# A change to a kernel

A Trainium2 kernel in raw Bass. Each change is traced through the code before it is run; then its result is given, and at the end why.

## The inputs

The reference program's inputs, by name, type and shape:

~~~text
L0_attn_a_x: float32 [4, 512, 128]
L0_attn_a_W: float32 [400, 128]
L0_attn_b_Wi: float32 [128, 128]
L0_attn_b_Wf: float32 [128, 128]
L0_attn_b_Wg: float32 [128, 128]
L0_attn_b_conv_i: float32 [128, 4]
L0_attn_b_conv_f: float32 [128, 4]
L0_attn_b_g_norm_weight: float32 [128]
L0_attn_b_Wo: float32 [128, 128]
L0_ffn_gate_w: float32 [8, 128]
L0_ffn_expert_bias: float32 [8]
L0_ffn_w1: float32 [8, 128, 352]
L0_ffn_w2: float32 [8, 352, 128]
L0_ffn_w3: float32 [8, 128, 352]
~~~

## The kernel

This version passes the check below. Parts that the changes do not touch are left out, as marked.

~~~python
from contextlib import ExitStack
import concourse.bass as bass
from concourse import mybir
F32 = mybir.dt.float32
BF16 = mybir.dt.bfloat16
I32 = mybir.dt.int32
U32 = mybir.dt.uint32
ALU = mybir.AluOpType
ACT = mybir.ActivationFunctionType
AX = mybir.AxisListType
ADD, SUB, MUL = ALU.add, ALU.subtract, ALU.mult
P = 128
B, T, C = 4, 512, 128
NT = B * T // P
TB = T // P
H, HS = 16, 8
VW = HS + 1
GH = 4
NG = H // GH
GROUPS = B * NG
NE, HID = 8, 352
HC = [(0, 128), (128, 128), (256, 96)]
HP = P * len(HC)
TOPK = 2
HT = NT // 2
JOBS = 23
ALL = 4 * JOBS
ROWS, OUTS = 12, 8
LN_EPS = 1e-5
LOG_EPS = 1e-7
CONV_K = 4
NEG = -1e30
OFF = [(i, j) for i in range(1, TB) for j in range(i)]
PAIR = {ij: n for n, ij in enumerate(OFF + [(j, j) for j in range(TB)])}
NOFF = len(OFF)
UNITS = 10
PAIRS = UNITS // 2
def unit_plan():
    plan = []
    for r in range(0, GH, 2):
        plan += [("diag", r), ("far", r), ("diag", r + 1), ("far", r + 1), ("mid", r)]
    return plan
PLAN = unit_plan()
def block_at(r, i, j):
    if i == j:
        return PLAN.index(("diag", r)), P * j
    if j == 1:
        return PLAN.index(("mid", r - r % 2)), 256 * (r % 2) + P * (i - 2)
    u = PLAN.index(("far", r))
    return (u, P * (i - 1)) if j == 0 else (u, 384)
def build(nc, x, W, Wi, Wf, Wg, conv_i, conv_f, gnw, Wo, gate_w, ebias, w1, w2, w3, out):
    x_rows = x.rearrange("b (t p) c -> p (b t) c", p=P)
    out_rows = out.rearrange("b (t p) c -> p (b t) c", p=P)
    xs_d = [nc.dram_tensor(f"scaled_rows{m}", [HT * TOPK * P, C], F32, kind="Internal").ap() for m in range(4)]
    parts_d = nc.dram_tensor("parts", [2, 2, H, 5, HS, T], BF16, kind="Internal").ap()
    gates_d = nc.dram_tensor("gates", [B, 2, 3, H, T], BF16, kind="Internal").ap()
    yr_d = [nc.dram_tensor(f"token_out{m}", [(HT * TOPK + JOBS) * P, C], F32, kind="Internal").ap() for m in range(4)]
    with ExitStack() as ctx:
        def sb(name, shape, dt=F32):
            return ctx.enter_context(nc.sbuf_tensor(name, shape, dt))
        def sem(name):
            return ctx.enter_context(nc.semaphore(name))
        ps = ctx.enter_context(nc.psum_tensor("ps", [P, 8, 512], F32))
        ident = sb("ident", [P, P])
        identb = sb("identb", [P, P], BF16)
# ... lines 66 to 69 left out
        negmask = sb("negmask", [P, TB, P], BF16)
# ... lines 71 to 81 left out
        WT = sb("WT", [P, 3 * C + H])
# ... lines 83 to 93 left out
        s_const = sem("s_const")
# ... lines 95 to 97 left out
        s_dve = sem("s_dve")
# ... lines 99 to 105 left out
        s_xT = sem("s_xT")
        s_out = sem("s_out")
        count = {"dve": 0, "act": 0, "pool": 0}
        own = {"dve": (nc.vector, s_dve), "act": (nc.scalar, s_act), "pool": (nc.gpsimd, s_pool)}
        def link(ins, who="dve"):
            count[who] += 1
            engine, done = own[who]
            ins.then_inc(done, 1)
            engine.wait_ge(done, count[who])
        def bc(ap, shape):
            return ap.to_broadcast(shape)
        NORMS = [(1, 0), (1, 1), (1, 2), (1, 3), (2, 0), (2, 1), (3, 0), (3, 1), (2, 2), (2, 3), (3, 2), (3, 3)]
        def norm_number(n, b):
            return b if n == 0 else B + NORMS.index((n, b))
        def batch(b):
            return slice(TB * b, TB * b + TB)
        def norm_stats_half(hf):
            v = nc.vector
            t = slice(HT * hf, HT * hf + HT)
            for i in range(HT * hf, HT * hf + HT):
                ins = v.bn_stats(st6[:, i, :], xt[:, i, :])
            link(ins)
            for i in range(HT * hf, HT * hf + HT):
                ins = v.bn_aggr(mv[:, i, :], st6[:, i, :])
            link(ins)
            v.tensor_scalar(lnv[:, t], mv[:, t, 1], LN_EPS, None, ADD).then_inc(s_var, 1)
        def norm_root_half(hf):
            g = nc.gpsimd
            t = slice(HT * hf, HT * hf + HT)
            g.wait_ge(s_var, hf + 1)
            g.tensor_tensor(lnr[:, t], lnv[:, t], mhalf[:, :], ALU.pow).then_inc(s_std, 1)
        def norm_apply_half(hf):
            v = nc.vector
            v.wait_ge(s_std, hf + 1)
            for i in range(HT * hf, HT * hf + HT):
                v.tensor_scalar(xh[:, i, :], xt[:, i, :], mv[:, i, 0:1], lnr[:, i:i + 1], SUB, MUL).then_inc(s_norm, 1)
        def by_scalar(n, b):
            return n == 1 and b < 3
        def norm_stats(n, b):
            norm_sums(n, b)
            norm_moments(n, b)
        def norm_sums(n, b):
            v = nc.vector
            if n == 1:
                v.wait_ge(s_xa, b + 1)
            if n == 2:
                v.wait_ge(s_xm, b + 1)
            if n == 3:
                v.wait_ge(s_xr, TB * (b + 1))
            for i in range(TB * b, TB * b + TB):
                ins = v.bn_stats(st6[:, i, :], xt[:, i, :])
            link(ins)
        def norm_moments(n, b):
            v = nc.vector
            for i in range(TB * b, TB * b + TB):
                ins = v.bn_aggr(mv[:, i, :], st6[:, i, :])
            link(ins)
            if by_scalar(n, b):
                link(v.tensor_scalar(mneg[:, batch(b)], mv[:, batch(b), 0], -1.0, None, MUL))
            v.tensor_scalar(lnv[:, batch(b)], mv[:, batch(b), 1], LN_EPS, None, ADD).then_inc(s_var, 1)
        def norm_root(n, b):
            g = nc.gpsimd
            g.wait_ge(s_var, 2 + NORMS.index((n, b)) + 1)
            ins = g.tensor_tensor(lnr[:, batch(b)], lnv[:, batch(b)], mhalf[:, 0:TB], ALU.pow)
            if by_scalar(n, b):
                link(ins, who="pool")
                ins = g.tensor_tensor(shift[:, batch(b)], mneg[:, batch(b)], lnr[:, batch(b)], MUL)
            ins.then_inc(s_std, 1)
        def norm_apply(n, b):
            v = nc.vector
            v.wait_ge(s_xTp, norm_number(n - 1, b) + 1)
            v.wait_ge(s_std, 2 + NORMS.index((n, b)) + 1)
            for i in range(TB * b, TB * b + TB):
                v.tensor_scalar(xh[:, i, :], xt[:, i, :], mv[:, i, 0:1], lnr[:, i:i + 1], SUB, MUL).then_inc(s_norm, 1)
        def norm_scalar(b, k):
            a = nc.scalar
            a.wait_ge(s_xTp, norm_number(0, b) + 1)
            a.wait_ge(s_std, 2 + NORMS.index((1, b)) + 1)
            for i in range(TB * b + 2 * k, TB * b + 2 * k + 2):
                a.activation(xh[:, i, :], xt[:, i, :], ACT.Identity, bias=shift[:, i:i + 1], scale=lnr[:, i:i + 1]).then_inc(s_nact, 1)
        def turn_tensor(n, b, bank):
            pe = nc.tensor
            if by_scalar(n, b):
                pe.wait_ge(s_nact, TB * (b + 1))
            else:
                pe.wait_ge(s_norm, TB * (norm_number(n, b) + 1 - (0 if n == 0 else 3)))
            for k in range(TB):
                ins = pe.transpose(ps[:, bank, P * k:P * k + P], xh[:, TB * b + k, :], ident[:, :])
            ins.then_inc(s_xTp, 1)
        def turn_scalar(n, b, bank):
            a = nc.scalar
            a.wait_ge(s_xTp, norm_number(n, b) + 1)
            stored = {1: hf_of(b), 2: 1 + hf_of(b), 3: 1 + hf_of(b)}.get(n, 0)
            if stored:
                a.wait_ge(s_xs, 32 * stored)
            a.activation(xT[:, 512 * b:512 * b + 512], ps[:, bank, :], ACT.Copy).then_inc(s_xT, 1)
        def hf_of(b):
            return b // 2
# ... lines 204 to 244 left out
        def gate_keys(G, r):
            own, n = slice(96, 102), T // 2
            free = xh[own, (2 + G % 2) * TB:(3 + G % 2) * TB, :].rearrange("p i c -> p (i c)")
            other = (WT[own, 0:n], keys[own, :]) if G % 2 else (tiled[own, 8 * C:8 * C + n], tiled[own, 8 * C + n:12 * C])
            return (free[:, 0:n], free[:, n:2 * n], *other)[r].bitcast(BF16)
        w2s = room2[:, 0:NE * len(HC) * C].rearrange("p (e k c) -> p e k c", e=NE, k=len(HC))
        att = ctx.enter_context(ExitStack())
        def asb(name, shape, dt=F32):
            return att.enter_context(nc.sbuf_tensor(name, shape, dt))
        keys = asb("keys", [P, T // 2])
        QS = asb("QS", [102, 2, 8, T], BF16)
        KS = asb("KS", [102, 2, 8, T], BF16)
        PP = asb("PP", [P, 2, UNITS, 512])
# ... lines 258 to 270 left out
        A = asb("A", [P, 3, 1024])
# ... lines 272 to 274 left out
        E = asb("E", [P, 4, 512])
        G3 = E[:, 0, 0:3 * TB * H].bitcast(BF16).rearrange("p (b i k h) -> p b i k h", b=2, i=TB, k=3)
        OT = asb("OT", [P, 7, P])
        tmp = asb("tmp", [P, 3, GH, VW])
        YS = asb("YS", [P, TB, H, VW])
# ... lines 280 to 304 left out
        s_keys = [sem("s_keys0"), sem("s_keys1")]
# ... lines 306 to 318 left out
        BK_S, BK_D, BK_OFF, BK_DIA, BK_T = 0, 4, 5, 6, 7
        NCONST = 17
        PARTS = 9
        STACKS = 16 * 7
        STORES = 16 * 9
        def proj_sync():
            sp = nc.sync
            for b in range(B):
                sp.dma_start(xt[:, TB * b:TB * b + TB, :], x_rows[:, TB * b:TB * b + TB, :]).then_inc(s_x, 16)
            sp.dma_start(Wrows[:, :, :], W[0:3 * C, :].rearrange("(n p) c -> p n c", p=P)).then_inc(s_w, 16)
            sp.dma_start(Wgr[:, :], W[3 * C:3 * C + H, :]).then_inc(s_w, 16)
            sp.dma_start(gwr[:, :], gate_w).then_inc(s_w, 16)
            sp.dma_start(ebt[:, :], ebias.partition_broadcast(P)).then_inc(s_eb, 16)
        def fill_sync():
            sp = nc.sync
            sp.wait_ge(s_const, 4)
            for t in (QS, KS):
                rows96 = t[72:96].rearrange("p s h t -> p (s h t)").bitcast(F32).rearrange("p (n c) -> p n c", c=C)
                sp.dma_start(rows96, bc(zeros[0:24, :].unsqueeze(1), [24, rows96.shape[1], C])).then_inc(s_fill, 16)
            wide = KS[96:102].rearrange("p s h t -> p (s h t)").bitcast(F32).rearrange("p (n c) -> p n c", c=C)
            sp.dma_start(wide, bc(zeros[0:6, :].unsqueeze(1), [6, wide.shape[1], C])).then_inc(s_fill, 16)
            gates = QS[96:102].rearrange("p s h (n c) -> p (s h n) c", c=P)
            sp.dma_start(gates, bc(onesb[0:6, :].unsqueeze(1), [6, gates.shape[1], P])).then_inc(s_fill, 16)
        def keys_sync(G):
            sp, b = nc.sync, G // NG
            if G < 2:
                sp.wait_ge(s_vzp, 3 + G)
                for r in range(GH):
                    gates = gate_keys(G, r)[0:3].rearrange("p (n c) -> p n c", c=P)
                    sp.dma_start(gates, bc(onesb[0:3, :].unsqueeze(1), [3, gates.shape[1], P])).then_inc(s_keys[G], 16)
            else:
                sp.wait_ge(s_D, GH * (G - 1))
            for r in range(GH):
                sp.dma_start(gate_keys(G, r)[3:6], gates_d[b, 1, :, GH * (G % NG) + r, :]).then_inc(s_keys[G % 2], 16)
        def stack_sync(n):
# ... lines 354 to 365 left out
            if n >= 2:
                sp.wait_ge(s_S, PAIRS * 2 * (n - 1))
                sp.wait_ge(s_D, 8 * (n - 1))
            heads = slice(8 * half, 8 * half + 8)
# ... lines 370 to 379 left out
            def part1(t, v):
                link(g.memset(t[:], v), who="pool")
            def triangle(t, op, fill, base, pattern, cm):
                g.affine_select(out=t[:], in_=t[:], compare_op=op, fill=fill, base=base,
                                pattern=pattern, channel_multiplier=cm).then_inc(s_const, 1)
# ... lines 385 to 414 left out
        def bound_pool(hf):
            g = nc.gpsimd
            g.wait_ge(s_mx, 4 * (hf + 1))
            b2 = slice(2 * hf, 2 * hf + 2)
            g.partition_all_reduce(mxa[:, b2, :].rearrange("p b n -> p (b n)"), mx[:, b2, :].rearrange("p b n -> p (b n)"),
                                   P, bass.bass_isa.ReduceOp.max).then_inc(s_mxa, 1)
        def weights_tensor():
            pe = nc.tensor
            pe.wait_ge(s_const, 1)
            pe.wait_ge(s_w, 48)
            for n in range(3):
                pe.transpose(ps[:, 7, P * n:P * n + P], Wrows[:, n, :], ident[:, :])
            pe.transpose(ps[:, 7, 3 * P:3 * P + H], Wgr[:, :], ident[0:H, 0:H])
            pe.transpose(ps[:, 7, 3 * P + H:3 * P + H + NE], gwr[:, :], ident[0:NE, 0:NE]).then_inc(s_wT, 1)
        def turn_first_tensor(b):
            if b >= 2:
                nc.tensor.wait_ge(s_xT, b - 1)
            turn_tensor(0, b, b % 2)
        def proj_tensor(b):
            pe = nc.tensor
            pe.wait_ge(s_xT, b + 1)
            if b == 0:
                pe.wait_ge(s_wTc, 2)
# ... lines 438 to 488 left out
        def gates_scalar(hf):
            a = nc.scalar
            t = slice(HT * hf, HT * hf + HT)
            a.wait_ge(s_vz, 4 * (hf + 1))
            link(a.activation(az[:, t], z[:, t], ACT.Abs), who="act")
            link(a.activation(az[:, t], az[:, t], ACT.Exp, scale=-1.0), who="act")
            a.activation(az[:, t], az[:, t], ACT.Ln, bias=1.0).then_inc(s_l, 1)
        def decays_scalar(hf):
            a = nc.scalar
            b2 = slice(2 * hf, 2 * hf + 2)
            a.wait_ge(s_dif, hf + 1)
            a.activation(dec[:, b2], dec[:, b2], ACT.Exp).then_inc(s_exp, 1)
            a.activation(rowf[:, b2, 1:TB, :], rowf[:, b2, 1:TB, :], ACT.Exp).then_inc(s_exp, 1)
        def gates_vector(hf):
# ... lines 503 to 505 left out
            v.wait_ge(s_l, hf + 1)
            v.scalar_tensor_tensor(lg[:, t], z[:, t], 0.0, az[:, t], ALU.min, SUB).then_inc(s_lg, 1)
            v.wait_ge(s_gp, hf + 1)
            own, whole = (ps[:, 6, o:o + HT * H].rearrange("p (b t h) -> p b t h", b=2, t=TB) for o in (0, HT * H))
# ... lines 510 to 527 left out
        def gate_rows_vector(b):
            v = nc.vector
            v.wait_ge(s_gTp, b + 1)
            v.tensor_copy(gk[:, b, 0, :], ps[0:3 * H, 7, :]).then_inc(s_gT, 1)
            v.wait_ge(s_gT, b + 1)
            v.tensor_scalar(gk[:, b, 1, :], gk[:, b, 0, :], -1.0, None, MUL).then_inc(s_gpart, 1)
        def bound_vector(hf):
            v = nc.vector
            for b in range(2 * hf, 2 * hf + 2):
                for n in range(2):
                    v.wait_ge(s_qk, 2 * b + n + 1)
                    v.tensor_reduce(mx[:, b, n:n + 1], qk[:, n, b, :], AX.X, ALU.max, apply_absolute_value=True).then_inc(s_mx, 1)
        def bound_scale_vector(hf):
            v = nc.vector
            b2 = slice(2 * hf, 2 * hf + 2)
            v.wait_ge(s_mxa, hf + 1)
            link(v.tensor_scalar(mxa[:, b2, :], mxa[:, b2, :], 1e-8, None, MUL))
            link(v.tensor_tensor(fs[:, b2], mxa[:, b2, 0], mxa[:, b2, 1], MUL))
            link(v.tensor_scalar(fs[:, b2], fs[:, b2], 1e-20, 1e30, ALU.max, ALU.min))
            link(v.reciprocal(fs[:, b2], fs[:, b2]))
            link(v.tensor_scalar(fs[:, b2], fs[:, b2], 1.25, 1.0, MUL, ALU.min))
            v.tensor_scalar(feps[:, b2], fs[:, b2], LOG_EPS, None, MUL).then_inc(s_fs, 1)
        def parts_vector(b, step):
            v = nc.vector
            pt = part[:, b % 2]
            done = PARTS * b
            n = (step - 1) % 2
            if step == 0:
                if b >= 2:
                    v.wait_ge(s_store, STORES * (b - 1))
                v.tensor_scalar(qk[:, 0, b, :], qk[:, 0, b, :], fs[:, b:b + 1], None, MUL).then_inc(s_part, 1)
            elif step <= 2:
                v.wait_ge(s_part, done + 1)
                v.tensor_copy(pt[:, n, 0, :], qk[:, n, b, :]).then_inc(s_part, 1)
            elif step <= 4:
                v.wait_ge(s_part, done + 3)
                v.tensor_tensor(rest[:, n, :], qk[:, n, b, :], pt[:, n, 0, :], SUB).then_inc(s_part, 1)
            elif step <= 6:
                v.wait_ge(s_part, done + 5)
                v.tensor_copy(pt[:, n, 1, :], rest[:, n, :]).then_inc(s_part, 1)
            else:
                v.wait_ge(s_part, done + 7)
                v.tensor_tensor(pt[:, n, 2, :], rest[:, n, :], pt[:, n, 1, :], SUB).then_inc(s_part, 1)
        def parts_scalar(b, step):
            a = nc.scalar
            n, k = (step - 1) % 2, step // 5
            a.wait_ge(s_part, PARTS * b + (5 if k else 1))
            a.activation(part[:, b % 2, n, k, :], rest[:, n, :] if k else qk[:, n, b, :], ACT.Copy).then_inc(s_part, 1)
        def decayed_pool(b, n):
            g = nc.gpsimd
            if n == 0:
                g.wait_ge(s_exp, 2 * (b // 2) + 2)
                g.wait_ge(s_vz, 2 * b + 2)
                if b >= 2:
                    g.wait_ge(s_pv, 2 * NG * (b - 1))
            j = OFF[n][1]
            g.tensor_tensor(vp[:, b % 2, n, :, :], va[:, TB * b + j, :, :],
                            bc(dec[:, b, n, :].unsqueeze(2), [P, H, VW]), MUL).then_inc(s_vp, 1)
        AT_OFF, AT_DIA = PAIRS + 3, PAIRS + 4
        AT_TAKE_OFF, AT_TAKE_DIA = PAIRS + 2, PAIRS + 3
        AT_TURN_OFF, AT_TURN_DIA = 2 * PAIRS + 1, 2 * PAIRS + 2
        LAST = PAIRS * (GROUPS + 1) + 4
        AT_NORMAL = (8, 9, 10)
        def at(U, offset, stage):
            G, n = divmod(U - offset, PAIRS)
            if 0 <= G < GROUPS and n == 0:
                stage(G)
        def heads_of(p):
            return [PLAN[u][1] for u in (2 * p, 2 * p + 1) if PLAN[u][0] == "diag"]
        def scores_tensor(G, p):
            pe = nc.tensor
            b, g = divmod(G, NG)
            n, half = 2 * b + g // 2, g % 2
            slot = n % 2
            U = PAIRS * G + p
            if p == 0 and half == 0:
                pe.wait_ge(s_stack[slot], STACKS * (b + 1))
            if p == 0:
                pe.wait_ge(s_keys[G % 2], 16 * GH * (G // 2 + 2))
            if U >= 2:
                pe.wait_ge(s_A, U - 1)
            for u in (2 * p, 2 * p + 1):
                kind, r = PLAN[u]
                bank = ps[:, BK_S + 2 * (U % 2) + u % 2, :]
                def block(col, width, r, j, t0):
                    h = 4 * half + r
                    return pe.matmul(bank[:, col:col + width], KS[:, slot, h, P * j:P * j + P],
                                     QS[:, slot, h, t0:t0 + width], start=True, stop=True)
                if kind == "diag":
                    for j in range(TB):
                        ins = block(P * j, P, r, j, P * j)
                elif kind == "far":
                    block(0, 384, r, 0, P)
                    ins = block(384, P, r, 2, 3 * P)
                else:
                    block(0, 256, r, 1, 2 * P)
                    ins = block(256, 256, r + 1, 1, 2 * P)
            ins.then_inc(s_S, 1)
            for r in heads_of(p):
                hh = GH * G + r
                if hh:
                    pe.wait_ge(s_E, hh)
                h = 4 * half + r
                dst = ps[:, BK_D, :]
                for j in range(TB):
                    pe.matmul(dst[:, P * j:P * j + P], gate_keys(G, r)[:, P * j:P * j + P], QS[96:102, slot, h, P * j:P * j + P],
                              start=(j == 0), stop=False, skip_group_check=True)
                pe.matmul(dst, identb[:, :], negmask[:, :, :].rearrange("p j t -> p (j t)"), start=False, stop=True,
                          skip_group_check=True).then_inc(s_D, 1)
        def off_sums_tensor(G):
            pe = nc.tensor
            b, g = divmod(G, NG)
            pe.wait_ge(s_vp, NOFF * (b + 1))
            pe.wait_ge(s_Q, PAIRS * (G + 1))
            if G:
                pe.wait_ge(s_Y, 2 * G - 1)
            for n, (i, j) in enumerate(OFF):
                for r in range(GH):
                    u, col = block_at(r, i, j)
                    ins = pe.matmul(ps[32 * r:32 * r + VW, BK_OFF, P * i:P * i + P], vp[:, b % 2, n, GH * g + r, :],
                                    PP[:, G % 2, u, col:col + P], start=(n == 0), stop=False, skip_group_check=True)
            ins.then_inc(s_pv, 1)
        def diagonal_sums_tensor(G):
            pe = nc.tensor
            b, g = divmod(G, NG)
            pe.wait_ge(s_PD, GH * (G + 1))
            if G:
                pe.wait_ge(s_Y, 2 * G)
            for j in range(TB):
                for r in range(GH):
                    u, col = block_at(r, j, j)
                    ins = pe.matmul(ps[32 * r:32 * r + VW, BK_DIA, P * j:P * j + P], va[:, TB * b + j, GH * g + r, :],
                                    PP[:, G % 2, u, col:col + P], start=(j == 0), stop=False, skip_group_check=True)
            ins.then_inc(s_pv, 1)
        def turn_sums_tensor(G, part2):
            pe = nc.tensor
            pe.wait_ge(s_Od if part2 else s_Oo, G + 1)
            bank = BK_DIA if part2 else BK_OFF
            for k in range(4) if part2 else range(3):
                ins = pe.transpose(ps[:, bank, P * k:P * k + P], OT[:, (3 if part2 else 0) + k, :], ident[:, :])
            ins.then_inc(s_OT, 1)
        def heads_tensor():
            pe = nc.tensor
            pe.wait_ge(s_gT, B)
            pe.wait_ge(s_vz, 2 * B)
# ... lines 673 to 675 left out
            for U in range(LAST):
                if U < PAIRS * GROUPS:
                    scores_tensor(*divmod(U, PAIRS))
                at(U, AT_OFF, off_sums_tensor)
                at(U, AT_DIA, diagonal_sums_tensor)
# ... lines 681 to 685 left out
        def heads_vector():
# ... lines 687 to 690 left out
            for U in range(LAST):
                if U < PAIRS * GROUPS:
# ... lines 693 to 696 left out
                    v.tensor_scalar(A[:, U % 3, :].bitcast(I32), ps[:, bank:bank + 2, :].rearrange("p k t -> p (k t)").bitcast(I32),
                                    0x7fffffff, None, ALU.bitwise_and).then_inc(s_A, 1)
                at(U, AT_TURN_OFF, lambda G: combine_vector(G, False))
                at(U, AT_TURN_DIA, lambda G: combine_vector(G, True))
# ... lines 701 to 724 left out
        def normal_vector(b, n):
            v = nc.vector
            if n == 0:
                link(v.reciprocal(rn[:, :, :], YS[:, :, :, HS]))
            if n == 1:
                link(v.tensor_tensor(YS[:, :, :, 0:HS], YS[:, :, :, 0:HS], bc(rn[:, :, :].unsqueeze(3), [P, TB, H, HS]), MUL))
            if n == 2:
                xb = xt[:, TB * b:TB * b + TB, :].rearrange("p t (h d) -> p t h d", h=H)
                v.tensor_tensor(xb, xb, YS[:, :, :, 0:HS], ADD).then_inc(s_xa, 1)
                v.wait_ge(s_xa, b + 1)
        def square_scalar(G, p):
            a = nc.scalar
            U = PAIRS * G + p
            a.wait_ge(s_A, U + 1)
            if G >= 2 and p == 0:
                a.wait_ge(s_pv, 2 * (G - 1))
            a.activation(PP[:, G % 2, 2 * p:2 * p + 2, :].rearrange("p k t -> p (k t)"), A[:, U % 3, :], ACT.Square,
                         bias=feps[:, G // NG:G // NG + 1]).then_inc(s_Q, 1)
        def gate_scalar(G, r):
            a = nc.scalar
            hh = GH * G + r
            a.wait_ge(s_D, hh + 1)
            if hh >= 4:
                a.wait_ge(s_PD, hh - 3)
            a.activation(E[:, hh % 4, :], ps[:, BK_D, :], ACT.Exp).then_inc(s_E, 1)
        def take_sums_scalar(G, diagonal):
            a = nc.scalar
            a.wait_ge(s_pv, 2 * G + 1 + diagonal)
            if G:
                a.wait_ge(s_OT, 2 * G - 1 + diagonal)
            if diagonal:
                a.activation(OT[:, 3:7, :].rearrange("p k t -> p (k t)"), ps[:, BK_DIA, :], ACT.Copy).then_inc(s_Od, 1)
            else:
                a.activation(OT[:, 0:3, :].rearrange("p k t -> p (k t)"), ps[:, BK_OFF, P:512], ACT.Copy).then_inc(s_Oo, 1)
# ... lines 759 to 776 left out
        def heads_pool():
            g = nc.gpsimd
            for G in range(GROUPS):
                for r in range(GH):
                    u = PLAN.index(("diag", r))
                    hh = GH * G + r
                    g.wait_ge(s_E, hh + 1)
                    g.wait_ge(s_Q, PAIRS * G + u // 2 + 1)
                    w = PP[:, G % 2, u, :]
                    g.tensor_tensor(w, w, E[:, hh % 4, :], MUL).then_inc(s_PD, 1)
# ... lines 787 to 813 left out
        s_rd = sem("s_rd")
# ... lines 815 to 817 left out
        s_rk = sem("s_rk")
# ... lines 819 to 825 left out
        s_id = sem("s_id")
# ... lines 827 to 830 left out
        s_AB = sem("s_AB")
# ... lines 832 to 856 left out
        BK_A, BK_B, BK_R, BK_Y, BK_F, BK_I, BK_X = 0, 1, 3, 4, 5, 6, 7
        TAIL = [81, 83, 85, 87]
        IN_HEADS = {'sums0': 31, 'moments0': 32, 'apply0': (34, 35), 'turn0': 37, 'sums1': 51, 'moments1': 52, 'apply1': (54, 55),
# ... lines 860 to 863 left out
        FIRST_FETCH = 58
        ROOTS_IN_HEADS = {26: 0, 42: 1, 59: 2}
        IN_FIRST = {'stats': 4, 'apply': 5, 'turn': 6, 'logits': 7, 'softmax': 8, 'exp': 8, 'top': 9, 'first': 10, 'second': 11,
                    'ranks': 12, 'weigh': 12, 'scale': (12, 13), 'slots': 13, 'spread': 14, 'lanes': (15, 16), 'number': 17,
                    'ids': 17, 'experts': 18, 'taps': 19}
        def later(first, scale):
            at = {'add x': (0, 1), 'stats x': (1, 2), 'apply x': (2, 3), 'turn x': (3, 4), 'project': (4, 6), 'taps': (4, 6),
                  'conv f': (4, 7), 'tanh': (5, 8), 'conv i': (5, 8), 'gate': (5, 8), 'silu': (6, 9), 'recur': (6, 9),
                  'squares': (7, 10), 'finish': (8, 10), 'means': (8, 10), 'out': (10, 11),
                  'stats y': (10, 12), 'apply y': (11, 13), 'turn y': (12, 14),
                  'logits': 15, 'softmax': 15, 'exp': 15, 'top': 16, 'first': 16, 'second': 17, 'ranks': 18, 'weigh': 17,
                  'scale': scale, 'slots': 18, 'spread': 19, 'lanes': (19, 20), 'number': 20, 'ids': 20, 'experts': 20,
                  'root x': (-2, -1), 'rms': (6, 8), 'root y': (8, 10)}
            return {k: tuple(n + first for n in slots) if type(slots) is tuple else slots + first for k, slots in at.items()}
        IN_LATER = {1: later(3, (17, 18)), 2: later(1, (18, 19))}
        LAST_SLOT = {0: JOBS, 1: 24, 2: JOBS, 3: JOBS}
        ADDS_IN_LAST = (4, 5)
        X_USES = [("turn", 1, 0), ("turn", 1, 1), ("logits", 0), ("ranks", 0), ("number", 0), ("turn", 1, 2), ("turn", 1, 3),
# ... lines 882 to 885 left out
        def bank_x_tensor(*which):
# ... lines 887 to 890 left out
            if kind == "turn":
                nc.tensor.wait_ge(s_xT, norm_number(*X_USES[n - 1][1:]) + 1)
            elif kind == "gate":
                nc.tensor.wait_ge(s_sg, k + 1)
            elif kind == "means":
                nc.tensor.wait_ge(s_ms, k + 1)
            else:
                nc.tensor.wait_ge({"logits": s_rd, "ranks": s_rk, "number": s_id}[kind], k + 1)
        def turn_x_tensor(n, b):
            bank_x_tensor("turn", n, b)
            turn_tensor(n, b, BK_X)
        def weights_sync():
            sp = nc.sync
            sp.wait_ge(s_part, PARTS * B)
            sp.wait_ge(s_store, STORES * B)
            sp.dma_start(w13[:, :, 0, 0:HID], w1.rearrange("e c h -> c e h")).then_inc(s_ww, 16)
            sp.dma_start(w13[:, :, 1, 0:HID], w3.rearrange("e c h -> c e h")).then_inc(s_ww, 16)
            for k, (h0, hw) in enumerate(HC):
                sp.dma_start(w2s[0:hw, :, k, :], w2[:, h0:h0 + hw, :].rearrange("e p c -> p e c")).then_inc(s_ww, 16)
        def prepare_tensor(m, stage):
            pe = nc.tensor
            n, hf = 1 + 2 * (m // 2), m % 2
            if stage == "logits":
                pe.wait_ge(s_xT, norm_number(n, 2 * hf + 1) + 1)
                bank_x_tensor("logits", m)
                for i in range(HT):
# ... lines 917 to 921 left out
                bank_x_tensor("ranks", m)
# ... lines 923 to 926 left out
                bank_x_tensor("number", m)
# ... lines 928 to 934 left out
        def prepare_scalar(m, stage):
            a = nc.scalar
            if stage == "exp":
                a.wait_ge(s_rd, m + 1)
                a.activation(L8[:], L8[:], ACT.Exp).then_inc(s_re, 1)
            if stage == "high":
                a.wait_ge(s_eq, m + 1)
                a.activation(injobid[:, :, 0, :], injob[:], ACT.Copy, scale=idhi[:, 0:1]).then_inc(s_in, 1)
        def scale_scalar(m, part2):
            a = nc.scalar
            hf = m % 2
            a.wait_ge(s_wts, m + 1)
            for i in range(TB * part2, TB * part2 + TB):
                for k in range(TOPK):
                    ins = a.activation(xs[:, i, k, :], xh[:, HT * hf + i, :], ACT.Copy, scale=wts[:, k, i:i + 1])
            ins.then_inc(s_scaled, 1)
        def prepare_vector(m, stage):
            v = nc.vector
            hf = m % 2
            def e8(ap):
                return bc(ap.unsqueeze(2), [P, HT, NE])
            def both(ap):
                return bc(ap.unsqueeze(1), [P, TOPK, HT, NE])
            def iom():
                return bc(iom8[:, :].unsqueeze(1), [P, HT, NE])
            if stage == "softmax":
# ... lines 961 to 965 left out
                link(v.tensor_reduce(m1[:, :], lgt, AX.X, ALU.max))
                v.tensor_tensor(L8[:], lgt, e8(m1[:, :]), SUB).then_inc(s_rd, 1)
            if stage == "top":
                v.wait_ge(s_re, m + 1)
# ... lines 970 to 989 left out
            if stage == "slots":
# ... lines 991 to 1001 left out
                link(v.scalar_tensor_tensor(cumE[:], bc(first[:, :].unsqueeze(2), [P, NE, HT]), float(P), cumE[:], MUL, ADD))
                v.tensor_tensor(base[:], rank, cumE[:].rearrange("p e t -> p t e"), ADD).then_inc(s_rk, 1)
                v.wait_ge(s_rk, m + 1)
            if stage == "spread":
                link(v.tensor_tensor(Q16[:], oh[:], both(base[:]), MUL))
# ... lines 1007 to 1023 left out
            if stage == "ids":
# ... lines 1025 to 1029 left out
                link(v.tensor_copy(id_out[:, hf, :], idf[:, :]))
                v.tensor_scalar(id_in[:, hf, :], idf[:, :], float(TOPK * HT * P - 1), None, ALU.min).then_inc(s_id, 1)
            if stage == "experts":
                link(v.tensor_tensor(cmpj[:], bc(iojob[:, :].unsqueeze(2), [P, JOBS, NE]), bc(ends[:, :].unsqueeze(1), [P, JOBS, NE]), ALU.is_ge))
# ... lines 1034 to 1036 left out
        VECTOR_STAGES = ("softmax", "top", "first", "second", "weigh", "slots", "spread", "spread2", "lanes0", "lanes1", "ids", "experts")
        def prepare_heads_tensor(U):
            for b in range(3):
                if U == IN_HEADS[f"turn{b}"]:
                    turn_x_tensor(1, b)
            for stage in ("logits", "ranks", "number"):
                if U == IN_HEADS[stage]:
                    prepare_tensor(0, stage)
        def prepare_heads_scalar(U, exp):
# ... lines 1046 to 1055 left out
            for b in range(3):
                if not exp and U + 1 == IN_HEADS[f"turn{b}"]:
                    turn_scalar(1, b, BK_X)
        def prepare_heads_vector(U):
            for b in range(3):
                if U == IN_HEADS[f"sums{b}"]:
                    norm_sums(1, b)
                if U == IN_HEADS[f"moments{b}"]:
                    norm_moments(1, b)
            for stage in VECTOR_STAGES:
                if U == IN_HEADS[stage]:
                    prepare_vector(0, stage)
        def prepare_heads_pool(hh):
            if hh in ROOTS_IN_HEADS:
                norm_root(1, ROOTS_IN_HEADS[hh])
            if hh >= FIRST_FETCH:
                gather_pool(hh - FIRST_FETCH)
        def scaled_sync(m):
            sp = nc.sync
            flat = xs_d[m].rearrange("(p i k) c -> p i k c", p=P, i=HT)
            for k in range(2):
                sp.wait_ge(s_scaled, 2 * m + k + 1)
                sp.dma_start(flat[:, TB * k:TB * k + TB], xs[:, TB * k:TB * k + TB]).then_inc(s_xs, 16)
        def gather_pool(J):
            g = nc.gpsimd
            m, s = divmod(J, JOBS)
            if s == 0:
                g.wait_ge(s_id, m + 1)
                g.wait_ge(s_xs, 32 * (m + 1))
            if J == 0:
                g.wait_ge(s_store, STORES * B)
            if J >= ROWS:
                g.wait_ge(s_tp, turns(J - ROWS))
            g.indirect_dma_start(rows[:, J % ROWS, :], None, xs_d[m],
                                 bass.IndirectOffsetOnAxis(ap=id_in[:, m % 2, s:s + 1], axis=0)).then_inc(s_row[J % ROWS], 16)
        def return_pool(J):
            g = nc.gpsimd
            m, s = divmod(J, JOBS)
            g.wait_ge(s_y, J + 1)
            g.indirect_dma_start(yr_d[m], bass.IndirectOffsetOnAxis(ap=id_out[:, m % 2, s:s + 1], axis=0),
                                 ysb[:, J % OUTS, :], None).then_inc(s_ret[J % OUTS], 16)
        def back_sync(layer, b):
            sp = nc.sync
            m, q = 2 * layer + b // 2, 4 * layer + b
            if b % 2 == 0:
                for k in range(OUTS):
                    sp.wait_ge(s_ret[k], 16 * len(range(k, JOBS * (m + 1), OUTS)))
            if q >= 2:
                sp.wait_ge(s_xm, q - 1)
            src = yr_d[m][0:HT * TOPK * P, :].rearrange("(p i k) c -> p i k c", p=P, i=HT)
            sp.dma_start(yb[:, b % 2], src[:, TB * (b % 2):TB * (b % 2) + TB]).then_inc(s_back[b % 2], 16)
        def add_vector(layer, b):
            v = nc.vector
            v.wait_ge(s_back[b % 2], 16 * (2 * layer + b // 2 + 1))
            y = yb[:, b % 2]
            link(v.tensor_tensor(y[:, :, 0, :], y[:, :, 0, :], y[:, :, 1, :], ADD))
            v.tensor_tensor(xt[:, batch(b), :], xt[:, batch(b), :], y[:, :, 0, :], ADD).then_inc(s_xm, 1)
        def steps(m, t):
            return (JOBS + 2) * m + t + 2
        def turns(J):
            m, s = divmod(J, JOBS)
            return steps(m, s - 1)
        def turn_tensor_step(m, t):
            pe = nc.tensor
            n = steps(m, t)
            if n >= 2:
                pe.wait_ge(s_t, n - 1)
            if 0 <= t - 1 < JOBS:
                J = JOBS * m + t - 1
                pe.wait_ge(s_hid, J + 1)
                for c in range(len(HC)):
                    ins = pe.transpose(ps[:, BK_R, P * c:P * c + P], hid[:, J % 2, P * c:P * c + P], ident[:, :])
            if t + 1 < JOBS:
                J = JOBS * m + t + 1
                pe.wait_ge(s_row[J % ROWS], 16 * (J // ROWS + 1))
                ins = pe.transpose(ps[:, BK_R, 3 * P:4 * P], rows[:, J % ROWS, :], ident[:, :])
            ins.then_inc(s_tp, 1)
        def turn_scalar_step(m, t):
            a = nc.scalar
            n = steps(m, t)
            a.wait_ge(s_tp, n)
            if 0 <= t - 1:
                a.wait_ge(s_AB, 2 * (JOBS * m + min(t, JOBS)))
            if 0 <= t - 3:
                a.wait_ge(s_yp, JOBS * m + t - 2)
            c0, c1 = 0 if 0 <= t - 1 < JOBS else 3, 4 if t + 1 < JOBS else 3
            a.activation(turned[:, n % 2, c0:c1, :].rearrange("p c l -> p (c l)"), ps[:, BK_R, P * c0:P * c1], ACT.Copy).then_inc(s_t, 1)
        experts = {}
        def load_expert(J):
            m, s = divmod(J, JOBS)
            experts[J] = nc.tensor.value_load(job_expert[0:1, m % 2, s:s + 1], min_val=0, max_val=NE - 1)
        def up_tensor(J):
            pe = nc.tensor
            m, s = divmod(J, JOBS)
            n = steps(m, s - 1)
            if s == 0:
                load_expert(J)
            e = experts[J]
            pe.wait_ge(s_t, n)
            if J:
                pe.wait_ge(s_silu, J)
            pe.matmul(ps[:, BK_A, 0:HID], turned[:, n % 2, 3, :], w13[:, bass.ds(e, 1), 0, :].squeeze(1), start=True, stop=True).then_inc(s_AB, 1)
            if J >= 2:
                pe.wait_ge(s_hid, J - 1)
            pe.matmul(ps[:, BK_B + J % 2, 0:HID], turned[:, n % 2, 3, :], w13[:, bass.ds(e, 1), 1, :].squeeze(1), start=True, stop=True).then_inc(s_AB, 1)
            if s + 1 < JOBS:
                load_expert(J + 1)
        def down_tensor(J):
            pe = nc.tensor
            m, s = divmod(J, JOBS)
            n = steps(m, s + 1)
            e = experts[J]
            pe.wait_ge(s_t, n)
            if J:
                pe.wait_ge(s_y, J)
            for c, (h0, hw) in enumerate(HC):
                ins = pe.matmul(ps[:, BK_Y, 0:P], turned[0:hw, n % 2, c, :], w2s[0:hw, bass.ds(e, 1), c, :].squeeze(1),
                                start=(c == 0), stop=(c == len(HC) - 1))
            ins.then_inc(s_yp, 1)
        def job_tensor(J):
            pe = nc.tensor
            m, s = divmod(J, JOBS)
            if J == 0:
                pe.wait_ge(s_ww, 16 * 5)
                pe.wait_ge(s_A, PAIRS * GROUPS)
                pe.wait_ge(s_E, GROUPS * GH)
            if s == 0:
                pe.wait_ge(s_job, m + 1)
                turn_tensor_step(m, -1)
            up_tensor(J)
            turn_tensor_step(m, s)
            if s >= 2:
                down_tensor(J - 2)
            between_tensor(m, s)
            if s == JOBS - 1:
                turn_tensor_step(m, JOBS)
                down_tensor(J - 1)
                down_tensor(J)
                for s in range(JOBS, LAST_SLOT[m]):
                    between_tensor(m, s)
        def between_tensor(m, s):
            if m == 0:
                if s == IN_FIRST["turn"]:
                    turn_x_tensor(1, 3)
                at = IN_FIRST
            elif m < 3:
                at = IN_LATER[m]
                for k in range(2):
                    b = 2 * m - 2 + k
                    if s == at["turn x"][k]:
                        turn_x_tensor(2, b)
                for k in range(2):
                    b = 2 * m - 2 + k
                    if s == at["project"][k]:
                        project_tensor(b)
                    if s == at["finish"][k]:
                        finish_tensor(b)
                    if s == at["turn y"][k]:
                        turn_x_tensor(3, b)
            else:
                return
            for stage in ("logits", "ranks", "number"):
                if s == at[stage]:
                    prepare_tensor(m + 1, stage)
        def silu_scalar(J):
            a = nc.scalar
            a.wait_ge(s_AB, 2 * J + 1)
            if J >= 2:
                a.wait_ge(s_hid, J - 1)
            a.activation(silu[:, J % 2, :], ps[:, BK_A, 0:HID], ACT.Silu).then_inc(s_silu, 1)
        def take_out_scalar(J):
            a = nc.scalar
            a.wait_ge(s_yp, J + 1)
            if J >= OUTS:
                a.wait_ge(s_ret[J % OUTS], 16 * (J // OUTS))
            a.activation(ysb[:, J % OUTS, :], ps[:, BK_Y, 0:P], ACT.Copy).then_inc(s_y, 1)
        def job_scalar(J):
            m, s = divmod(J, JOBS)
            if s == 0:
                turn_scalar_step(m, -1)
            silu_scalar(J)
            turn_scalar_step(m, s)
            if s >= 2:
                take_out_scalar(J - 2)
            between_scalar(m, s)
            if s == JOBS - 1:
                turn_scalar_step(m, JOBS)
                take_out_scalar(J - 1)
                take_out_scalar(J)
                for s in range(JOBS, LAST_SLOT[m]):
                    between_scalar(m, s)
        def between_scalar(m, s):
            if m == 0:
                at = IN_FIRST
                if s == at["turn"]:
                    turn_scalar(1, 3, BK_X)
            elif m < 3:
                at = IN_LATER[m]
                for k in range(2):
                    b = 2 * m - 2 + k
                    if s == at["tanh"][k]:
                        tanh_scalar(b)
                    if s == at["silu"][k]:
                        silu_in_scalar(b)
                    if s == at["turn x"][k]:
                        turn_scalar(2, b, BK_X)
                for k in range(2):
# ... lines 1263 to 1265 left out
                    if s == at["squares"][k]:
                        squares_scalar(b)
                    if s == at["turn y"][k]:
                        turn_scalar(3, b, BK_X)
            else:
                return
            if s == at["exp"]:
                prepare_scalar(m + 1, "exp")
# ... lines 1274 to 1278 left out
        def mix_vector(J):
            v = nc.vector
            m, s = divmod(J, JOBS)
            v.wait_ge(s_silu, J + 1)
            v.wait_ge(s_AB, 2 * J + 2)
            if J >= 2:
                v.wait_ge(s_tp, steps(*divmod(J - 2, JOBS)) + 1)
            v.tensor_tensor(hid[:, J % 2, 0:HID], silu[:, J % 2, :], ps[:, BK_B + J % 2, 0:HID], MUL).then_inc(s_hid, 1)
        def job_vector(J):
            v = nc.vector
            m, s = divmod(J, JOBS)
            if J == 0:
                v.wait_ge(s_D, GROUPS * GH)
                link(v.memset(hid[:, :, HID:HP], 0.0))
            mix_vector(J)
            between_vector(m, s)
            if s == JOBS - 1:
                for s in range(JOBS, LAST_SLOT[m]):
                    between_vector(m, s)
# ... lines 1298 to 1345 left out
        def rec_sync():
            sp = nc.sync
            sp.wait_ge(s_S, PAIRS * GROUPS)
            sp.wait_ge(s_D, GROUPS * GH)
            for k, w in enumerate((Wf, Wi, Wg)):
                sp.dma_start(win[:, k, :], w).then_inc(s_wh, 16)
            sp.dma_start(wout[:, :], Wo).then_inc(s_wh, 16)
            for k, w in enumerate((conv_f, conv_i)):
                sp.dma_start(cw[:, k, :], w).then_inc(s_wh, 16)
            sp.dma_start(gn[:, :], gnw.rearrange("(d a) -> d a", a=1)).then_inc(s_wh, 16)
        def norm_weight_vector():
            v = nc.vector
            v.wait_ge(s_wh, 16 * 7)
            v.tensor_scalar(gnh[:, :], gn[:, :], -0.5, None, MUL).then_inc(s_gnh, 1)
        def project_tensor(b):
            pe = nc.tensor
            pe.wait_ge(s_xT, norm_number(2, b) + 1)
            if b == 0:
                pe.wait_ge(s_wh, 16 * 7)
# ... lines 1365 to 1372 left out
        def taps_scalar(b):
            a = nc.scalar
            if b == 0:
                a.wait_ge(s_wh, 16 * 7)
            if b >= 2:
                a.wait_ge(s_rec, b - 1)
                a.wait_ge(s_og, b - 1)
            for k, (bank, to) in enumerate(((BK_F, fg), (BK_I, ui))):
                a.wait_ge(s_raw, 3 * b + k + 1)
                a.activation(to[:, b % 2, :], ps[:, bank, :], ACT.Copy, scale=cw[:, k, CONV_K - 1:CONV_K]).then_inc(s_tap, 1)
            a.wait_ge(s_raw, 3 * b + 3)
            a.activation(sg[:, b % 2, :], ps[:, BK_X, :], ACT.Silu).then_inc(s_sg, 1)
        def conv_vector(b, k):
            v = nc.vector
            bank, to, done = ((BK_F, fg, s_cf), (BK_I, ui, s_ci))[k]
            v.wait_ge(s_tap, 2 * b + k + 1)
            for d in range(1, CONV_K):
                tap = cw[:, k, CONV_K - 1 - d:CONV_K - d]
                ins = v.scalar_tensor_tensor(to[:, b % 2, d:T], ps[:, bank, 0:T - d], tap, to[:, b % 2, d:T], MUL, ADD)
                if d < CONV_K - 1:
                    link(ins)
            ins.then_inc(done, 1)
        def tanh_scalar(b):
            a = nc.scalar
            a.wait_ge(s_cf, b + 1)
            a.activation(th[:, b % 2, :], fg[:, b % 2, :], ACT.Tanh, scale=0.5).then_inc(s_th, 1)
        def silu_in_scalar(b):
            a = nc.scalar
            a.wait_ge(s_ci, b + 1)
            a.activation(si[:, b % 2, :], ui[:, b % 2, :], ACT.Silu).then_inc(s_si, 1)
        def gate_vector(b):
            v = nc.vector
            v.wait_ge(s_th, b + 1)
            v.tensor_scalar(fg[:, b % 2, :], th[:, b % 2, :], 0.5, 0.5, MUL, ADD).then_inc(s_fg, 1)
# ... lines 1407 to 1422 left out
        def squares_scalar(b):
            a = nc.scalar
            a.wait_ge(s_rec, b + 1)
            if b >= 2:
                a.wait_ge(s_ho, b - 1)
            a.activation(osq[:, b % 2, :], rec[:, b % 2, :], ACT.Square, scale=0.5).then_inc(s_sq, 1)
        def out_bank(b):
            return BK_I if b % 2 else BK_F
        def finish_tensor(b):
            pe = nc.tensor
            pe.wait_ge(s_og, b + 1)
            if b % 2 == 0:
                pe.wait_ge(s_cf, b + 2)
            for t in range(TB):
                pe.matmul(ps[:, out_bank(b), P * t:P * t + P], og[:, b % 2, P * t:P * t + P], wout[:, :], start=True, stop=True)
            pe.wait_ge(s_sq, b + 1)
            bank_x_tensor("means", b)
            for t in range(TB):
                ins = pe.matmul(ps[:, BK_X, t:t + 1], osq[:, b % 2, P * t:P * t + P], ones[:, 0:1], start=True, stop=True)
            ins.then_inc(s_ho, 1)
        def means_vector(b):
            v = nc.vector
            v.wait_ge(s_ho, b + 1)
            v.tensor_scalar(msq[:, b, :], ps[:, BK_X, 0:TB], 1.0 / C, LN_EPS, MUL, ADD).then_inc(s_ms, 1)
        def rms_pool(b):
            g = nc.gpsimd
            g.wait_ge(s_ms, b + 1)
            g.tensor_tensor(rms[:, b, :], msq[:, b, :], mhalf[:, 0:TB], ALU.pow).then_inc(s_rt, 1)
        def output_vector(b):
            v = nc.vector
            v.wait_ge(s_rt, b + 1)
            for t in range(TB):
                i = TB * b + t
                v.scalar_tensor_tensor(xt[:, i, :], ps[:, out_bank(b), P * t:P * t + P], rms[:, b, t:t + 1], xt[:, i, :], MUL, ADD).then_inc(s_xr, 1)
# ... lines 1457 to 1470 left out
        def fetch_behind(J):
            m, s = divmod(J, JOBS)
            return (J - ROWS, max(17 + s // 2, J - 9), max(2 * JOBS - 1, J - 9), max(3 * JOBS - 3 + s // 2, J - 9))[m]
        def jobs_pool():
            fetched = ROWS
            for J in range(ALL):
                m, s = divmod(J, JOBS)
                if s == 0:
                    between_pool(m, -1)
                return_pool(J)
                between_pool(m, s)
                while fetched < ALL and J >= fetch_behind(fetched):
                    gather_pool(fetched)
                    fetched += 1
# ... lines 1485 to 1511 left out
        def _(g):
            const_pool()
            heads_pool()
            for J in range(GROUPS * GH - FIRST_FETCH, ROWS):
                gather_pool(J)
            jobs_pool()
        @block.scalar
        def _(a):
            proj_scalar(0)
            proj_scalar(1)
            gates_scalar(0)
            proj_scalar(2)
            proj_scalar(3)
            gates_scalar(1)
            decays_scalar(0)
            decays_scalar(1)
            heads_scalar()
            for J in range(len(TAIL), ALL):
                job_scalar(J)
        @block.tensor
        def _(pe):
            weights_tensor()
            for b in range(3):
                turn_first_tensor(b)
                proj_tensor(b)
            turn_first_tensor(3)
            gates_tensor(0)
            proj_tensor(3)
            gates_tensor(1)
            heads_tensor()
            for J in range(len(TAIL), ALL):
                job_tensor(J)
# ... lines 1544 to 1566 left out
_INS = ['L0_attn_a_x', 'L0_attn_a_W', 'L0_attn_b_Wi', 'L0_attn_b_Wf', 'L0_attn_b_Wg', 'L0_attn_b_conv_i',
        'L0_attn_b_conv_f', 'L0_attn_b_g_norm_weight', 'L0_attn_b_Wo', 'L0_ffn_gate_w', 'L0_ffn_expert_bias',
        'L0_ffn_w1', 'L0_ffn_w2', 'L0_ffn_w3']
def kernel(**inputs):
# ... lines 1571 to 1576 left out
    for name in _INS:
        a = _np.ascontiguousarray(inputs[name])
        arrays[f"in_{name}_dram"] = a
        args.append(nc.dram_tensor(f"in_{name}_dram", a.shape, _mybir.dt.from_np(a.dtype), kind="ExternalInput").ap())
    args.append(nc.dram_tensor("out_0_dram", (B, T, C), F32, kind="ExternalOutput").ap())
# ... lines 1582 to 1585 left out
~~~

## The check

Each version is built for the chip and then run in the instruction-level simulator with its race detector on. The run must end, and the outputs must be finite and agree with the reference within bounds. A version can fail by a data race, a semaphore race, a deadlock, NaN or inf, wrong values, a read of memory that it has not written, or a refusal by the build. The simulator fills memory that was never written with NaN and refuses most reads of bytes that still belong to an earlier tile.

## Change 1, to the kernel above

~~~diff
--- before.py
+++ after.py
@@ -594,6 +594,12 @@
                 stage(G)
         def heads_of(p):
             return [PLAN[u][1] for u in (2 * p, 2 * p + 1) if PLAN[u][0] == "diag"]
+        def hold_tensor(U):
+            if any(IN_HEADS[f"turn{b}"] - 1 <= U <= IN_HEADS[f"turn{b}"] + 2 for b in range(3)):
+                return
+            for k in range(2):
+                nc.tensor.matmul(ps[:, BK_T, 256:512], identb[:, :], negmask[:, 2 * k:2 * k + 2, :].rearrange("p j t -> p (j t)"),
+                                 start=True, stop=True)
         def scores_tensor(G, p):
             pe = nc.tensor
             b, g = divmod(G, NG)
@@ -604,6 +610,7 @@
                 pe.wait_ge(s_stack[slot], STACKS * (b + 1))
             if p == 0:
                 pe.wait_ge(s_keys[G % 2], 16 * GH * (G // 2 + 2))
+            hold_tensor(U)
             if U >= 2:
                 pe.wait_ge(s_A, U - 1)
             for u in (2 * p, 2 * p + 1):
@@ -623,6 +630,7 @@
                     block(0, 256, r, 1, 2 * P)
                     ins = block(256, 256, r + 1, 1, 2 * P)
             ins.then_inc(s_S, 1)
+            hold_tensor(U)
             for r in heads_of(p):
                 hh = GH * G + r
                 if hh:
@@ -1111,10 +1119,10 @@
             link(v.tensor_tensor(y[:, :, 0, :], y[:, :, 0, :], y[:, :, 1, :], ADD))
             v.tensor_tensor(xt[:, batch(b), :], xt[:, batch(b), :], y[:, :, 0, :], ADD).then_inc(s_xm, 1)
         def steps(m, t):
-            return (JOBS + 2) * m + t + 2
+            return (JOBS + 3) * m + t + 3
         def turns(J):
             m, s = divmod(J, JOBS)
-            return steps(m, s - 1)
+            return steps(m, s - 2)
         def turn_tensor_step(m, t):
             pe = nc.tensor
             n = steps(m, t)
@@ -1125,8 +1133,8 @@
                 pe.wait_ge(s_hid, J + 1)
                 for c in range(len(HC)):
                     ins = pe.transpose(ps[:, BK_R, P * c:P * c + P], hid[:, J % 2, P * c:P * c + P], ident[:, :])
-            if t + 1 < JOBS:
-                J = JOBS * m + t + 1
+            if t + 2 < JOBS:
+                J = JOBS * m + t + 2
                 pe.wait_ge(s_row[J % ROWS], 16 * (J // ROWS + 1))
                 ins = pe.transpose(ps[:, BK_R, 3 * P:4 * P], rows[:, J % ROWS, :], ident[:, :])
             ins.then_inc(s_tp, 1)
@@ -1134,11 +1142,11 @@
             a = nc.scalar
             n = steps(m, t)
             a.wait_ge(s_tp, n)
-            if 0 <= t - 1:
-                a.wait_ge(s_AB, 2 * (JOBS * m + min(t, JOBS)))
+            if t + 2 < JOBS and JOBS * m + t + 1 > 0:
+                a.wait_ge(s_AB, 2 * (JOBS * m + max(0, t + 1)))
             if 0 <= t - 3:
                 a.wait_ge(s_yp, JOBS * m + t - 2)
-            c0, c1 = 0 if 0 <= t - 1 < JOBS else 3, 4 if t + 1 < JOBS else 3
+            c0, c1 = 0 if 0 <= t - 1 < JOBS else 3, 4 if t + 2 < JOBS else 3
             a.activation(turned[:, n % 2, c0:c1, :].rearrange("p c l -> p (c l)"), ps[:, BK_R, P * c0:P * c1], ACT.Copy).then_inc(s_t, 1)
         experts = {}
         def load_expert(J):
@@ -1147,7 +1155,7 @@
         def up_tensor(J):
             pe = nc.tensor
             m, s = divmod(J, JOBS)
-            n = steps(m, s - 1)
+            n = turns(J)
             if s == 0:
                 load_expert(J)
             e = experts[J]
@@ -1181,8 +1189,10 @@
                 pe.wait_ge(s_E, GROUPS * GH)
             if s == 0:
                 pe.wait_ge(s_job, m + 1)
+                turn_tensor_step(m, -2)
+            up_tensor(J)
+            if s == 0:
                 turn_tensor_step(m, -1)
-            up_tensor(J)
             turn_tensor_step(m, s)
             if s >= 2:
                 down_tensor(J - 2)
@@ -1232,8 +1242,10 @@
         def job_scalar(J):
             m, s = divmod(J, JOBS)
             if s == 0:
+                turn_scalar_step(m, -2)
+            silu_scalar(J)
+            if s == 0:
                 turn_scalar_step(m, -1)
-            silu_scalar(J)
             turn_scalar_step(m, s)
             if s >= 2:
                 take_out_scalar(J - 2)
~~~

### Trace

1. The hunks, in order.
 - `hold_tensor(U)` is new: two bf16 matmuls into `ps[:, BK_T, 256:512]` (bank 7), reading `identb` and `negmask`, with no wait and no increment. It is skipped for U from turn-1 to turn+2, for b=0..2.
 - `scores_tensor` calls it twice: before the `s_A` wait, and after the `s_S` increment.
 - `steps` becomes `(JOBS+3)*m+t+3`, and `turns` becomes `steps(m, s-2)`.
 - `turn_tensor_step` transposes row t+2 instead of t+1 into `BK_R` columns 384:512.
 - `turn_scalar_step` has a new `s_AB` wait and a new `c1`.
 - `up_tensor` uses `n = turns(J)`.
 - `job_tensor` and `job_scalar` gain a step -2, and step -1 moves behind the first up or silu.

2. Step numbering. The steps of one m run t=-2..23, which is 26 steps. For m=0, t=-2 gives 1 and t=23 gives 26; for m=1, t=-2 gives 27. `s_tp` and `s_t` rise by one per step, so the counts are contiguous. At m=3, t=23 the count is 104 = 4*26. `ins` exists in every step: t=-2, -1 and 0 transpose a row, t=22 and 23 transpose hid.

3. Does `up_tensor` read the right slot of `turned`? Row s is turned at t=s-2. The count is `turns(J)=26m+s+1`, and `turned[:, n%2, 3, :]` uses the same n. Job 0 reads n=1, job 1 reads n=2, job 22 reads n=23. `pe.wait_ge(s_t, n)` covers each.

4. Can scalar overwrite chunk 3 before it is used? Step t has the parity of step t-2, whose chunk 3 is read by up(t). The wait is `2*(JOBS*m + max(0, t+1))`. At t=0, m=0 it is 2, both matmuls of job 0; at t=10 it is 22, jobs 0..10; at t=20 it is 42, jobs 0..20. For t=21..23, c1 is 3 and chunk 3 stays untouched. For m=1, t=-2 and t=-1 wait for 46, all earlier jobs. For m=0 those two steps are the first writes of their slots. The reuse is covered.

5. Chunks 0..2: step t overwrites what down(t-3) read. `a.wait_ge(s_yp, JOBS*m+t-2)` covers t>=3. At t=1 and t=2 of m=1 the earlier readers are down of jobs 22 and 21. Scalar has already passed `take_out_scalar`, which waits on `s_yp` for both. This closes.

6. Could the new order deadlock at a module's start? The tensor queue runs step -2, up(0), step -1, step 0. Scalar runs step -2, silu(0), step -1, step 0. Step -1 on the tensor side waits for `s_t` of step -2, which scalar issues first. silu(0) needs `s_AB` 1 from up(0), already ahead. Scalar step 0 waits for `s_AB` 2, also ahead of tensor step 0. In job 1, up(1) waits for `s_t` 2 and `s_silu` 1, both produced in job 0. Scalar step 1 needs `s_AB` 4, from up(1), before tensor step 1. No cycle appears.

7. `BK_R` is rewritten only after `pe.wait_ge(s_t, n-1)`. `mix_vector` waits for `steps(J-2)+1`, the step t=(J-2)+1 that transposes hid of J-2. For s=1 this is step 23 of the previous m, which does transpose job 22. Correct.

8. Is each row fetched early enough when it is needed one job sooner? Row J is turned in job J-2, before down(J-4), so its fetch may stand behind a return of at most J-5 within a module. For m=0 the lag is J-12. In m=1, J=23 stands behind 17 and J=33 behind 24. In m=2, J=46..54 stand behind 45, whose down ends before job 46; J=57 stands behind 48. In m=3, J=69 stands behind 66, J=75 behind 69 (limit 70), J=81 behind 72. J=69 also waits for `s_id` 4, made in slot 21 of m=2. Steps of that slot need no new row, since 21+2 is not below 23. Row reuse waits for `turns(J-12)`, the step that really transposes that row. `between_pool` is partly left out, but the printed lines give no cycle.

9. Operands of `hold_tensor`: `negmask[:, 2k:2k+2, :]` is 256 bf16 columns and `identb` is 128x128. The output is 256 fp32 columns, 1024 bytes inside one bank. These are legal, and each matmul is its own start/stop group. `negmask` is read by the diagonal scores already; the start waits in `heads_tensor` are left out. `s_gT` reaching B ends the gate-row reads of bank 7 before the loop.

10. Who else uses bank 7 while holds run? `BK_X` is 7 too. The printed order of uses is turn(1,0), turn(1,1), logits 0, ranks 0, number 0, turn(1,2), turn(1,3). `prepare_heads_tensor` runs turns 0..2 and all three m=0 stages inside the heads loop. The turns are read over the whole bank by scalar in `turn_scalar`. With turn0 at 37, holds stop for U=36..39. The hold at U=40 sits before that iteration's `s_A` wait, yet U=38 has already waited for `s_E` 31 (hh = 28+3). Whether scalar places that gate behind its turn rests on the left-out order of `heads_scalar`, so nothing is concluded there.

11. Do the same windows cover logits, ranks and number? The skip tests only `turn{b}`. The logits are read by vector: `lgt` in the softmax stage, followed by `s_rd`. The ranks are read in the slots stage before `s_rk`, the number result before `s_id`. The next regular user of the bank waits in `bank_x_tensor`: `{"logits": s_rd, "ranks": s_rk, "number": s_id}[kind], k + 1`. `hold_tensor` waits for none of these.

12. Is there another order? After number 0 or ranks 0 at some U, the tensor queue reaches the hold of U+1 before any new wait in `scores_tensor`, or only a key wait. The second hold of U+1 stands behind `s_A` >= U, that is, vector's absolute value for index U-1. Vector may still be ahead of or inside its read of bank 7. Three vector stages would all have to fit inside skip windows that end at turn+2 or start at turn2-1. The slots, spread and lanes chain between ranks and number makes that unlikely, though the exact stage numbers are left out.

13. Do disjoint columns save it? Logits for 8 tiles by 8 experts plausibly lie below column 256, which explains the choice 256:512; the exact columns are left out. The Trainium skill's PSUM page says that two engines on one bank and quadrant collide even at disjoint columns, reads included, and that the guard must go by bank. Holds write all 128 partitions of bank 7, so every quadrant read by vector is touched. The remaining protection would be luck of timing.

14. Weighing. The deeper turn pipeline closes on every count. The fault left is the unguarded hold write into bank 7 while vector reads logits, ranks or number there. It leaves bytes intact if columns are disjoint, so values would hold, and the failure would appear as a bank conflict reported by the race check. The forecast is a data race in the heads loop, tempered by the unseen stage numbers and columns.

Verdict before the run: it fails with a data race (chance of passing: 36 in 100).

### Result

The version failed with a data race.

~~~text
PsumBankConflict: PSUM bank conflict (core 0): PE WRITE(ps) and the earlier DVE READ(ps) both use PSUM bank 7, partitions 0-31, and nothing orders them: the earlier instruction is DVE instruction #249 and engine PE is only synchronized with DVE instructions through #246.
Prior Instruction I-11235 : DVE TensorReduce wait:S[s_const]>=17 out=[dt.float32@m1_set:[[8, 128], [1, 8]]] in=[dt.float32@ps_set+3584:[[4096, 128], [8, 8], [1, 8]]] op=AluOpType.max axis=AxisListType.X  update:S[s_dve]++1
Current Instruction I-4710 :  PE Matmult wait:S[s_keys0]>=512 out=[dt.float32@ps_set+3840:[[4096, 128], [1, 256]]] in=[dt.bfloat16@negmask_set:[[512, 128], [1, 256]], dt.bfloat16@identb_set:[[128, 128], [1, 128]]] start_tensor_calc=True stop_tensor_calc=True tile_size=(128, 128) tile_position=(0, 0) 
~~~

## Trying a fix

Steps 11 to 13 found this fault. The `Matmult` to `ps_set+3840` is the hold at U=60: its `s_keys0` wait of 512 gives G=12, p=0. The DVE `TensorReduce` #249 at `ps_set+3584` is the softmax read; PE knows DVE only through #246.

~~~diff
--- before.py
+++ after.py
@@ -596,6 +596,12 @@
             return [PLAN[u][1] for u in (2 * p, 2 * p + 1) if PLAN[u][0] == "diag"]
         def hold_tensor(U):
-            if any(IN_HEADS[f"turn{b}"] - 1 <= U <= IN_HEADS[f"turn{b}"] + 2 for b in range(3)):
+            uses = [(IN_HEADS[f"turn{b}"] - 1, IN_HEADS[f"turn{b}"] + 2, s_xT, norm_number(1, b) + 1) for b in range(3)]
+            uses += [(IN_HEADS[stage] - 1, IN_HEADS[reader] + 3, done, 1)
+                     for stage, reader, done in (("logits", "softmax", s_rd), ("ranks", "slots", s_rk), ("number", "ids", s_id))]
+            if any(first <= U <= last for first, last, done, n in uses):
                 return
+            for first, last, done, n in uses:
+                if U > last:
+                    nc.tensor.wait_ge(done, n)
             for k in range(2):
                 nc.tensor.matmul(ps[:, BK_T, 256:512], identb[:, :], negmask[:, 2 * k:2 * k + 2, :].rearrange("p j t -> p (j t)"),
~~~

Holds now stay out from each bank 7 use until three indices past its vector reader, and later ones wait for `s_rd`, `s_rk`, `s_id` or `s_xT`. By then `s_A` likely already implies that the reader ran, so the waits should close no cycle. The risks are left-out loop order, a reader in another stage, and a fault in the deeper turn pipeline that the early stop hid; the trace found none there. Chance of passing: 77 in 100.

The patched version passed the check.

The run confirms that the holds now keep clear of every reader of bank 7 in the simulator; the patched version was not run on a chip. Every hold after the windows stands behind the waits on `s_rd`, `s_rk` and `s_id`, so its order after the three vector reads is real and does not rest on timing. The reported hold at U=60 is itself likely dropped by the logits window; the stage numbers that would show this are left out. Neither the windows nor any of the waits were tested alone. Holds near the three stages are given up. The forecast's "three indices past its vector reader" is false for turns: scalar reads them, and their window ends at turn+2. The margin of three guessed at left-out loop order.

## Why change 1 failed

The deciding rule is bank exclusion, from the message and the Trainium skill's PSUM page: a TensorE write and a VectorE read of one bank and quadrant collide even at disjoint columns. If they overlap in time, a chip raises the error and the read can be wrong. Before the change there were no hold writes, and the regular users of bank X went through the waits in `bank_x_tensor`.

The trace in hindsight. The forecast was right, by the right cause. Steps 11 and 13 decided it: no hold waits for `s_rd`, and disjoint columns do not help.

Step 12 is false in "or only a key wait": at p 0 with half 0, `s_stack[slot]` is awaited too, and G = 12 is such a group (g = 0). Neither wait is on DVE. Step 14's "so values would hold" is false for a chip: by the same page a colliding read mostly returns wrong data even at disjoint columns, though the bytes in the bank are intact.

The result settles step 13's guess (the logits lie in columns 0..63) and step 12's doubt, for the logits read. The ranks and number reads are likely exposed too, but no run reported them.

The pipeline of steps 2 to 8 stands unchanged in the patched version, which passed. Steps 10, 12 and 13 leaned on left-out stage numbers, `heads_scalar` or columns, and step 8 on the left-out part of `between_pool`.

To carry over. When filler matmuls are added to a PSUM bank that other stages share, list every access to that bank by another engine in the quadrants that the fillers write. Check that a wait, or a chain of waits, orders each of them against the fillers before and after it. Disjoint columns do not replace that order.
